# A change to a kernel

A Trainium2 kernel in Tile. Each change is traced through the code before it is run; then its result is given, and at the end why.

## The inputs

From the reference program:

~~~python
kernel_name = 'mk_conv_preact_d2_conv_nchw256_27b024'
~~~

The reference program's inputs, by name, type and shape:

~~~text
x: float32 [8, 256, 64, 64]
L0_conv_w1: float32 [32, 256]
L0_conv_b1: float32 [32]
L0_conv_w2: float32 [32, 256]
L0_conv_b2: float32 [32]
L0_conv_w3: float32 [256, 256]
L0_conv_b3: float32 [256]
L0_conv_bn1_g: float32 [320]
L0_conv_bn1_b: float32 [320]
L0_conv_bn1_m: float32 [320]
L0_conv_bn1_v: float32 [320]
L0_conv_cw1: float32 [32, 320]
L0_conv_bn2_g: float32 [32]
L0_conv_bn2_b: float32 [32]
L0_conv_bn2_m: float32 [32]
L0_conv_bn2_v: float32 [32]
L0_conv_cw2: float32 [288, 32]
L0_conv_cb2: float32 [288]
L1_conv_Wq: float32 [256, 256]
L1_conv_bq: float32 [256]
L1_conv_Wk: float32 [256, 256]
L1_conv_bk: float32 [256]
L1_conv_Wv: float32 [256, 256]
L1_conv_bv: float32 [256]
L1_conv_Wp: float32 [64, 2]
L1_conv_bp: float32 [64]
L1_conv_Wfc: float32 [2304, 256]
L1_conv_w1: float32 [256, 1, 3, 3]
L1_conv_w2: float32 [256, 1, 3, 3]
L1_conv_rate1: float32 []
L1_conv_rate2: float32 []
~~~

## The kernel

This version passes the check below.

~~~python
from contextlib import ExitStack
import numpy as np
import concourse.bass as bass
import concourse.tile as tile
from concourse import mybir
from concourse.masks import make_identity
from concourse._compat import with_exitstack
F32 = mybir.dt.float32
BF16 = mybir.dt.bfloat16
AF = mybir.ActivationFunctionType
ALU = mybir.AluOpType
AX = mybir.AxisListType
PSUM = bass.MemoryType.PSUM
DRAM = bass.MemoryType.DRAM
P = 128
C = 256
NCT = C // P
H = W = 64
HW = H * W
R = 8
BAND = R * W
NB = H // R
GN_EPS = 1e-5
BN_EPS = 1e-5
REL = 32
KK = 9
NQR = P // REL
SR = R // NQR
SHARE = C // REL
PIECE = SR * W
RUN = (SR - 1) * (W + 2) + W
HALF = P // 2
HP = W + 2
HR = R + 2
HEADS = 4
HD = C // HEADS
KA = 7
PAD = KA // 2
WP = W + 2 * PAD
TQ = 8
NT = W // TQ
NQ = TQ * TQ
RP = R + 2 * PAD
KW = TQ + 2 * PAD
NKEY = KW * KW
CHUNK = R * KW
NPROB = 2 * CHUNK
NEG = -1.0e30
TABLES = "natural_log_exp_and_others"
AHEAD = NB + 4
AHEAD0 = AHEAD + NB + 1
STEPS = NCT * NT // 2
TAPS = (((0, 1), (2,)), ((3,), (4,)), ((5,), (6,)), ((7,), (8,))), tuple(((k, k + 1, k + 2), ()) for k in (0, 3, 6))
TAPS_AT = (-1, 1, 3, 5), (0, 2, 4)
PRODUCTS_AT = ((1, 2, 4), (1, 2), (1, 2), (1, 2)), ((7, 14, 10), (9, 17, 13), (12, 20, 16))
CB3, CBQ, CBK, CBP, CWP0, CWP1, CW1, CW2, CBV = 0, 1, 2, 3, 4, 5, 6, 15, 24
NCHAN = 25
PG, PB, PM, PV, PB21, PG2, PB2, PM2, PV2, PCB2 = 0, 3, 6, 9, 12, 13, 14, 15, 16, 17
NPAR = 26
RLOC, RR1, RR2 = 0, WP, WP + 1
NROW = WP + 2
def taps(first, last, i, j):
    r0, r1 = max(first, 1 - i), min(last, H + 1 - i)
    return r0, r1, max(0, 1 - j), min(W, W + 1 - j)
@with_exitstack
def conv_layers_kernel(ctx: ExitStack, tc: tile.TileContext, ins: dict, out: bass.AP):
    nc = tc.nc
    x_in = ins["x"]
    B = x_in.shape[0]
    const = ctx.enter_context(tc.tile_pool(name="const", bufs=1))
    def x_tile(use, b, i):
        bufs = {"xs": 1, "xc": 2, "xr": 2}[use]
        return w0.tile([P, NCT, BAND], F32, tag=use, name=f"{use}_{b}_{i}", bufs=bufs)
    def load_x(b, i, use, t=None):
        t = x_tile(use, b, i) if t is None else t
        nc.sync.dma_start(
            out=t, in_=x_in[b].rearrange("(t p) n -> p t n", p=P)[:, :, i * BAND : (i + 1) * BAND]
        )
        return t
    late = []
    def load(name, shape, src=None, now=True):
        t = const.tile(shape, F32, name=f"c_{name}")
        late.append(lambda: nc.scalar.dma_start(out=t, in_=ins[name] if src is None else src))
        if now:
            late.pop()()
        return t
    nc.scalar.preload_act_table_set(TABLES)
    gmat = load("gmat", [P, P])
    par = load("par", [P, NPAR])
    chan = load("chan", [P, NCT, NCHAN], ins["chan"].rearrange("(t p) n -> p t n", p=P))
    rowp = load("rowp", [P, NROW], ins["rowp"].partition_broadcast(P))
    w12 = load("w12", [P, NCT, 2 * REL], ins["w12"].rearrange("(t p) n -> p t n", p=P))
    w3 = load("w3", [P, NCT, C], ins["w3"].rearrange("(t p) n -> p t n", p=P))
    c1 = load("c1", [P, 3, REL])
    gq = load("gq", [P, P])
    gc = load("gc", [P, NCT, P])
    c2 = load("c2", [P, KK, HALF], now=False)
    wq = load("wq", [P, NCT, C], ins["wq"].rearrange("(t p) n -> p t n", p=P), now=False)
    wk = load("wk", [P, NCT, C], ins["wk"].rearrange("(t p) n -> p t n", p=P), now=False)
    wv = load("wv", [P, NCT, C], ins["wv"].rearrange("(t p) n -> p t n", p=P), now=False)
    wfc_in = ins["wfc"].rearrange("(t p) k n -> p t k n", p=P)
    wfc = load("wfc", [P, NCT, KK - 1, C], wfc_in[:, :, : KK - 1], now=False)
    ident = const.tile([P, P], F32, name="ident")
    make_identity(nc, ident)
    mask = load("mask", [P, NKEY], now=False)
    probs = [const.tile([P, 2, NPROB], F32, name=f"prob_{i}") for i in range(3)]
    x3n = [const.tile([P, R, HP], F32, name=f"x3n_{ct}") for ct in range(NCT)]
    h2n = [const.tile([P, SR, HP], F32, name=f"h2n_{i}") for i in range(2)]
    h2s = const.tile([P, SR, HP], F32, name="h2s")
    for t in probs + x3n + h2n + [h2s]:
        nc.gpsimd.memset(t, 0.0)
    def inverse_root(v):
        nc.scalar.activation(v, v, AF.Ln)
        nc.scalar.activation(v, v, AF.Exp, scale=-0.5)
    def rstd_(out_, var, eps):
        nc.vector.tensor_scalar(out_, var, eps, None, ALU.add)
        inverse_root(out_)
    bn1s = const.tile([P, 3], F32, name="bn1s")
    bn1b = const.tile([P, 3], F32, name="bn1b")
    bn2s = const.tile([P, 1], F32, name="bn2s")
    bn2b = const.tile([P, 1], F32, name="bn2b")
    for s, t, g, b_, m, v, n, p in (
        (bn1s, bn1b, PG, PB, PM, PV, 3, P),
        (bn2s, bn2b, PG2, PB2, PM2, PV2, 1, P),
    ):
        rstd_(s, par[:p, v : v + n], BN_EPS)
        nc.vector.tensor_mul(s, s, par[:p, g : g + n])
        nc.vector.tensor_mul(t, s, par[:p, m : m + n])
        nc.vector.tensor_sub(t, par[:p, b_ : b_ + n], t)
    bq = const.tile([P, NCT], F32, name="bq")
    for ct in range(NCT):
        nc.vector.tensor_scalar(bq[:, ct : ct + 1], chan[:, ct, CBQ : CBQ + 1], HD**-0.5, None, ALU.mult)
    rate1, rate2 = rowp[:, RR1 : RR1 + 1], rowp[:, RR2 : RR2 + 1]
    bv = const.tile([P, NCT], F32, name="bv")
    for ct in range(NCT):
        nc.vector.tensor_mul(bv[:, ct : ct + 1], chan[:, ct, CBV : CBV + 1], rate1)
    loc = rowp[:, RLOC : RLOC + WP]
    pecol = const.tile([P, W], F32, name="pecol")
    perow = const.tile([P, WP], F32, name="perow")
    nc.vector.tensor_scalar(
        pecol, loc[:, PAD : PAD + W], chan[:, 0, CWP0 : CWP0 + 1], chan[:, 0, CBP : CBP + 1], ALU.mult, ALU.add
    )
    nc.vector.tensor_scalar(perow, loc, chan[:, 0, CWP1 : CWP1 + 1], None, ALU.mult)
    stat = ctx.enter_context(tc.tile_pool(name="stat", bufs=2))
    w0 = ctx.enter_context(tc.tile_pool(name="l0", bufs=2))
    w1 = ctx.enter_context(tc.tile_pool(name="l1", bufs=2))
    ps = ctx.enter_context(tc.tile_pool(name="ps", bufs=1, space=PSUM))
    dram = ctx.enter_context(tc.tile_pool(name="dram", bufs=3 * NB, space=DRAM))
    def layer1_loads():
        last = w1.tile([P, NCT, 1, C], F32, tag="oc", name="last", bufs=1)
        for f in late:
            f()
        nc.scalar.dma_start(out=last, in_=wfc_in[:, :, KK - 1 :])
        def first():
            nc.vector.tensor_scalar(wv, wv, rate1, None, ALU.mult)
        def difference(kt):
            nc.vector.tensor_sub(wfc[:, kt], wfc[:, kt], last[:, kt].to_broadcast([P, KK - 1, C]))
        return [first, lambda: difference(0), lambda: difference(1)]
    class Image:
        def __init__(self):
            self.x2, self.x3, self.x3q, self.xg, self.xc, self.x1 = {}, {}, {}, {}, {}, {}
            self.yp, self.vc, self.vd, self.vt, self.xr, self.pe = {}, {}, {}, {}, {}, {}
            self.qb, self.kb, self.hid, self.sums = {}, {}, {}, {}
    images = [Image() for b in range(B)]
    place, later = [0], []
    def after(n, f):
        later.append((place[0] + n, f))
    def advance():
        place[0] += 1
        ready = [f for p, f in later if p <= place[0]]
        later[:] = [d for d in later if d[0] > place[0]]
        for f in ready:
            f()
    def gn_affine(sts, means, name, done):
        n = len(sts)
        mv = stat.tile([P, n, 2], F32, name=f"mv_{name}", tag=f"mv{n}")
        for ct, st in enumerate(sts):
            nc.vector.bn_aggr(mv[:, ct, :], st)
        mean, var = mv[:, :, 0], mv[:, :, 1]
        gm, d, sc, bi = (stat.tile([P, n], F32, name=f"{v}_{name}", tag=f"{v}{n}") for v in ("gm", "d", "sc", "bi"))
        def group_means(v, k):
            pg = ps.tile([P, n], F32, name=f"pg_{name}_{k}", tag="gen", bufs=4)
            nc.tensor.matmul(pg, means, v, start=True, stop=True)
            return pg
        def a1():
            pg = group_means(mean, 0)
            after(2, lambda: a2(pg))
        def a2(pg):
            nc.vector.tensor_copy(gm, pg)
            for ct in range(n):
                c = slice(ct, ct + 1)
                nc.vector.tensor_scalar(d[:, c], pg[:, c], mean[:, c], None, ALU.subtract)
                nc.vector.tensor_scalar(d[:, c], d[:, c], d[:, c], var[:, c], ALU.mult, ALU.add)
            after(5, a3)
        def a3():
            pg = group_means(d, 1)
            after(2, lambda: a4(pg))
        def a4(pg):
            nc.vector.tensor_scalar(sc, pg, GN_EPS, None, ALU.add)
            after(2, a5)
        def a5():
            inverse_root(sc)
            after(4, a6)
        def a6():
            for ct in range(n):
                c = slice(ct, ct + 1)
                nc.vector.tensor_scalar(bi[:, c], gm[:, c], sc[:, c], -1.0, ALU.mult, ALU.mult)
            done(sc, bi)
        after(3, a1)
    def first_stats(b, i, use="xs", t=None, n=9):
        im = images[b]
        if i == 0:
            im.st0 = stat.tile([P, NCT, NB, 6], F32, tag="st", name=f"st0_{b}")
        x = load_x(b, i, use, t)
        def take():
            for ct in range(NCT):
                nc.vector.bn_stats(im.st0[:, ct, i, :], x[:, ct, :])
        after(n, take)
        return x
    def scaled_weights(b):
        im = images[b]
        def scale(sc, bi):
            im.w12s = w0.tile([P, NCT, 2 * REL], F32, tag="w12s", name=f"w12s_{b}", bufs=1)
            im.w3s = w0.tile([P, NCT, C], F32, tag="w3s", name=f"w3s_{b}", bufs=1)
            for kt in range(NCT):
                nc.scalar.activation(im.w12s[:, kt], w12[:, kt], AF.Copy, scale=sc[:, kt : kt + 1])
                nc.scalar.activation(im.w3s[:, kt], w3[:, kt], AF.Copy, scale=sc[:, kt : kt + 1])
            after(5, lambda: through(bi))
        def through(bi):
            pb = ps.tile([P, 1 + NCT], F32, tag="gen", name=f"pb_{b}", bufs=4)
            for m, to, w in ((0, 0, w12), (0, 64, w12), (1, 0, w3[:, :, :P]), (2, 0, w3[:, :, P:])):
                for kt in range(NCT):
                    nc.tensor.matmul(
                        pb[to : to + w.shape[2], m : m + 1], w[:, kt], bi[:, kt : kt + 1],
                        start=(kt == 0), stop=(kt == NCT - 1),
                    )
            after(2, lambda: biases(pb))
        def biases(pb):
            im.bias = w0.tile([P, 1 + NCT], F32, tag="bias", name=f"bias_{b}")
            nc.vector.tensor_add(im.bias[:, 0:1], pb[:, 0:1], par[:, PB21 : PB21 + 1])
            for ct in range(NCT):
                nc.vector.tensor_add(
                    im.bias[:, 1 + ct : 2 + ct], pb[:, 1 + ct : 2 + ct], chan[:, ct, CB3 : CB3 + 1]
                )
        gn_affine([im.st0[:, ct] for ct in range(NCT)], gmat, f"a{b}", scale)
    def small_maps(b, i, home):
        im = images[b]
        p12 = home[:, 2 * P :].rearrange("p (r c) -> p r c", r=R // 2)
        for kt in range(NCT):
            for u in range(2):
                nc.tensor.matmul(
                    p12[64 * u : 64 * u + 64], im.w12s[:, kt, :],
                    im.xc[i][:, kt, u * BAND // 2 : (u + 1) * BAND // 2],
                    start=(kt == 0), stop=(kt == NCT - 1),
                )
        im.x2[i] = w0.tile([P, HR, W], F32, tag="x2", name=f"x2_{b}_{i}", bufs=2)
        return lambda u: write_maps(b, i, p12, u)
    def write_maps(b, i, p12, half):
        im = images[b]
        t, bias = im.x2[i], im.bias
        for u in half:
            r, o = u * R // 2, 64 * u
            for q, (dst, src) in enumerate(((1, 0), (0, 0), (0, 1))):
                n = W - (q != 1)
                nc.scalar.activation(
                    t[32 * q : 32 * q + 32, r + 1 : r + 1 + R // 2, dst : dst + n],
                    p12[o : o + 32, :, src : src + n], AF.Identity, bias=bias[o : o + 32, 0:1],
                )
            nc.scalar.activation(
                t[96:128, r : r + R // 2, :], p12[o + 32 : o + 64], AF.Identity, bias=bias[o + 32 : o + 64, 0:1]
            )
        if half[-1] == 0:
            return
        nc.gpsimd.tensor_copy(t[0:32, 1 : 1 + R, 0:1], t[0:32, 1 : 1 + R, 2:3])
        nc.gpsimd.tensor_copy(t[64:96, 1 : 1 + R, W - 1 : W], t[64:96, 1 : 1 + R, W - 3 : W - 2])
        if i == 0:
            nc.gpsimd.tensor_copy(t[0:96, 0, :], t[0:96, 2, :])
        else:
            nc.gpsimd.tensor_copy(t[0:96, 0, :], im.x2[i - 1][0:96, R, :])
            nc.gpsimd.tensor_copy(im.x2[i - 1][0:96, R + 1, :], t[0:96, 1, :])
        if i == NB - 1:
            nc.gpsimd.tensor_copy(t[0:96, R + 1, :], t[0:96, R - 1, :])
    def value_maps(b, i, mt, alone):
        im = images[b]
        if mt == 0:
            im.x3[i] = dram.tile([C, R, HP], F32, tag="x3", name=f"x3_{b}_{i}")
        p3 = ps.tile([P, BAND], F32, tag="gen", name=f"p3_{b}_{i}_{mt}", bufs=4)
        for kt in range(NCT):
            nc.tensor.matmul(
                p3, im.w3s[:, kt, mt * P : (mt + 1) * P], im.xc[i][:, kt, :],
                start=(kt == 0), stop=(kt == NCT - 1),
            )
        p3 = p3.rearrange("p (r c) -> p r c", r=R)
        bias = im.bias[:, 1 + mt : 2 + mt]
        if b == 0 and i < 2:
            nc.vector.tensor_scalar(x3n[mt][:, :, 1 : 1 + W], p3, bias, None, ALU.add)
        else:
            nc.scalar.activation(x3n[mt][:, :, 1 : 1 + W], p3, AF.Identity, bias=bias)
        queue = nc.scalar if alone else nc.sync
        queue.dma_start(out=im.x3[i][mt * P : (mt + 1) * P], in_=x3n[mt])
    def values_by_group(b, i):
        im = images[b]
        t = im.x3q[i] = w0.tile([P, SHARE, SR + 2, HP], F32, tag="x3q", name=f"x3q_{b}_{i}", bufs=2)
        x3 = {j: im.x3[j].rearrange("(g s) r c -> g s r c", s=SHARE) for j in range(max(i - 1, 0), min(i + 2, NB))}
        for q in range(NQR):
            d = t[q * REL : (q + 1) * REL]
            lo, hi = max(q * SR - 1, 0), min(q * SR + SR + 1, R)
            nc.sync.dma_start(out=d[:, :, lo - q * SR + 1 : hi - q * SR + 1], in_=x3[i][:, :, lo:hi])
            if q == 0 and i == 0:
                nc.gpsimd.memset(d[:, :, 0], 0.0)
            elif q == 0:
                nc.sync.dma_start(out=d[:, :, 0], in_=x3[i - 1][:, :, R - 1])
            if q == NQR - 1 and i == NB - 1:
                nc.gpsimd.memset(d[:, :, SR + 1], 0.0)
            elif q == NQR - 1:
                nc.sync.dma_start(out=d[:, :, SR + 1], in_=x3[i + 1][:, :, 0])
    def x_by_group(b, i, alone):
        tag, pool = ("ex", w1) if alone else ("xg", w0)
        t = pool.tile([P, SHARE, SR, W], F32, tag=tag, name=f"xg_{b}_{i}", bufs=3 if alone else 2)
        images[b].xg[i] = t
        nc.sync.dma_start(out=t.rearrange("p s r c -> p (s r c)"), in_=ins["xg"][b, i])
    def hidden_maps(b, i, alone, gap):
        im = images[b]
        hids = []
        h2 = h2n[i % 2][:, :, :W]
        def hidden(t):
            n = P if t == 0 else 96
            tag, bufs = ("hid", 2) if alone or t < 2 else ("xs", 1)
            hid = w0.tile([P, R, W], F32, tag=tag, name=f"hid_{b}_{i}_{t}", bufs=bufs)
            nc.scalar.activation(
                hid[:n], im.x2[i][:n, t : t + R, :], AF.Relu, bias=bn1b[:n, t : t + 1], scale=bn1s[:n, t : t + 1]
            )
            hids.append(hid)
        def conv(home, first, last, start, stop):
            ph = home[:, 2 * P : 3 * P].rearrange("p (r c) -> p r c", r=SR)
            for t in range(first, last):
                n = P if t == 0 else 96
                for q in range(NQR):
                    nc.tensor.matmul(
                        ph[q * REL : (q + 1) * REL], c1[:n, t], hids[t][:n, q * SR : (q + 1) * SR],
                        start=(t == start), stop=(t == stop),
                    )
            return ph
        def relu(v):
            for a, z in ((0, HALF), (HALF, 0)):
                o, z = slice(a, a + HALF), slice(z, z + HALF)
                nc.scalar.activation(h2s[o, :, :W], v[z], AF.Relu, bias=bn2b[z], scale=bn2s[z])
            nc.scalar.activation(h2, v, AF.Relu, bias=bn2b, scale=bn2s)
        def inner(home):
            ph = conv(home, 0, 3, 0, 2)
            after(1, lambda: relu(ph))
        hidden(0)
        after(3 if alone else 5, lambda: hidden(1))
        if alone:
            home = ps.tile([P, 4 * P], F32, tag="acc", name=f"ph_{b}_{i}")
            after(7, lambda: conv(home, 0, 2, 0, 2))
            after(8, lambda: hidden(2))
            after(12, lambda: after(gap, lambda ph=conv(home, 2, 3, 0, 2): relu(ph)))
        else:
            after(18, lambda: hidden(2))
        return [inner]
    def tap_weights(b, i, u, alone, at):
        im = images[b]
        lots = TAPS[alone][u]
        ks = [k for lot in lots for k in lot]
        n = len(ks)
        pws = [
            ps.tile([P, len(lot), SR * HP], F32, tag="gen", name=f"pw_{b}_{i}_{u}_{r}", bufs=4)
            for r, lot in enumerate(lots) if lot
        ]
        side = [slice(0, HALF), slice(HALF, P)]
        for m in range(len(lots[0])):
            for q in range(2):
                for r, lot in enumerate(lots):
                    if m < len(lot):
                        h2 = (h2n[i % 2] if q == r else h2s)[side[r]].rearrange("p r c -> p (r c)")
                        nc.tensor.matmul(pws[r][side[q], m], c2[side[r], lot[m]], h2, start=True, stop=True)
        weights = [pw[:, m] for pw, lot in zip(pws, lots) for m in range(len(lot))]
        def product(j):
            k = ks[j]
            if alone and j == n - 1:
                prod = w1.tile([P, NCT, RP, W], F32, tag="yp", name=f"prod_{b}_{i}_{k}", bufs=3)
                prod = prod.rearrange("p t r c -> p (t r c)")[:, : SHARE * SR * HP]
                prod = prod.rearrange("p (s n) -> p s n", s=SHARE)
            else:
                prod = w0.tile([P, SHARE, SR * HP], F32, tag="prod", name=f"prod_{b}_{i}_{k}", bufs=3)
            at = k // 3 * HP + k % 3
            nc.vector.scalar_tensor_tensor(
                prod[:, :, :RUN], weights[j][:, :RUN].unsqueeze(1).to_broadcast([P, SHARE, RUN]),
                par[:, PCB2 + k : PCB2 + k + 1],
                im.x3q[i].rearrange("p s r c -> p s (r c)")[:, :, at : at + RUN], ALU.add, ALU.mult,
            )
            if alone and j == n - 1:
                after(9, lambda: gather(prod))
            else:
                nc.gpsimd.tensor_add(im.xg[i], im.xg[i], rows(prod))
            if k == KK - 2 + (not alone):
                if alone:
                    after(15, combine)
                after(16 if alone else 7, take)
        def rows(v):
            return v.rearrange("p s (r c) -> p s r c", c=HP)[..., :W]
        def gather(prod):
            if u == 0:
                im.part = score_tile(f"sum_{b}_{i}").rearrange("p t (s r c) -> p t s r c", r=SR, c=W)
            for t in range(2):
                nc.tensor.matmul(
                    im.part[:, t], ident, rows(prod)[:, t * SHARE // 2 : (t + 1) * SHARE // 2],
                    start=(u == 0), stop=(u == KK // n - 1),
                )
        def combine():
            x = im.xg[i].rearrange("p s r c -> p (s r c)")
            nc.vector.tensor_add(x, im.part.rearrange("p t s r c -> p (t s r c)"), x)
        def take():
            x = im.xg[i]
            if i == 0:
                im.st1 = stat.tile([P, 2 * NB, 6], F32, tag="st1", name=f"st1_{b}")
            for t in range(2):
                v = x[:, t * SHARE // 2 : (t + 1) * SHARE // 2].rearrange("p s r c -> p (s r c)")
                nc.vector.bn_stats(im.st1[:, 2 * i + t, :], v)
            im.x1[i] = dram.tile([NQR, NCT, P, PIECE], F32, tag="x1", name=f"x1_{b}_{i}")
            if alone:
                after(9, lambda: keep(nc.scalar))
            else:
                keep(nc.sync)
        def keep(queue):
            queue.dma_start(
                out=im.x1[i].rearrange("q t (g s) n -> (q t g) (s n)", s=SHARE),
                in_=im.xg[i].rearrange("p s r c -> p (s r c)"),
            )
        for j in range(n):
            after(at[j], lambda j=j: product(j))
    def norm_rows(b):
        im = images[b]
        def keep(sc, bi):
            both = stat.tile([P, 2], F32, name=f"both_{b}", tag="both")
            nc.vector.tensor_copy(both[:, 0:1], sc)
            nc.vector.tensor_copy(both[:, 1:2], bi)
            after(3, lambda: by_channel(both))
        def by_channel(both):
            pg = ps.tile([P, NCT, 2], F32, tag="gen", name=f"pgc_{b}", bufs=4)
            for ct in range(NCT):
                nc.tensor.matmul(pg[:, ct], gc[:, ct], both, start=True, stop=True)
            after(2, lambda: take(pg))
        def take(pg):
            im.aff = stat.tile([P, NCT, 2], F32, name=f"aff_{b}", tag="aff")
            nc.vector.tensor_copy(im.aff, pg)
        gn_affine([im.st1], gq, f"b{b}", keep)
    def load_x1(b, i, ct, to, queue):
        queue.dma_start(
            out=to.rearrange("p (q n) -> p q n", q=NQR),
            in_=images[b].x1[i].rearrange("q t p n -> t p q n")[ct],
        )
    def load_rows(b, i, queue):
        im = images[b]
        yp = im.yp[i] = w1.tile([P, NCT, RP, W], F32, tag="yp", name=f"yp_{b}_{i}", bufs=3)
        def rows(at, j, q, first, last):
            v = yp[:, :, at : at + (last - first) // W].rearrange("p t r c -> p t (r c)")
            queue.dma_start(out=v, in_=im.x1[j][q].rearrange("t p n -> p t n")[:, :, first:last])
        for ct in range(NCT):
            load_x1(b, i, ct, yp[:, ct, PAD : PAD + R].rearrange("p r c -> p (r c)"), queue)
        if i:
            rows(0, i - 1, NQR - 2, PIECE - W, PIECE)
            rows(1, i - 1, NQR - 1, 0, PIECE)
        if i < NB - 1:
            rows(PAD + R, i + 1, 0, 0, PIECE)
            rows(PAD + R + SR, i + 1, 1, 0, W)
    def normalise(b, i, ct):
        im = images[b]
        v = im.yp[i][:, ct, PAD if i == 0 else 0 : PAD + R if i == NB - 1 else RP]
        nc.scalar.activation(v, v, AF.Identity, bias=im.aff[:, ct, 1:2], scale=im.aff[:, ct, 0:1])
    def strided(v, at, *dims):
        return bass.AP(v.tensor, v.offset + at, [v.ap[0], *dims])
    def value_rows(j):
        first, last = (PAD, R + 1) if j == 0 else (0, R) if j < NB else (R - 1, R + PAD)
        return first, last, first if j < NB else 0
    def values(b, j, half):
        im = images[b]
        if half == 0:
            tag, bufs = ("ex", 3) if (b, j) == (0, 1) else ("vc", 1)
            im.vc[j] = w1.tile([P, R // 2, C], F32, tag=tag, name=f"vc_{b}_{j}", bufs=bufs)
        vc, yp = im.vc[j], im.yp[min(j, NB - 1)]
        first, last, _ = value_rows(j)
        pv = ps.tile([P, 2, C], F32, tag="gen", name=f"pv_{b}_{j}_{half}", bufs=4)
        for g in range(2):
            r = first + 4 * half + 2 * g
            if r >= last:
                break
            for kt in range(NCT):
                nc.tensor.matmul(
                    pv[:, g], yp[:, kt, r : r + 2].rearrange("p r c -> p (r c)"), wv[:, kt],
                    start=(kt == 0), stop=(kt == NCT - 1),
                )
            n = g + 1
        def take():
            nc.scalar.copy(vc[:, 2 * half : 2 * half + n], pv[:, :n])
        return take
    def store_values(b, j):
        im = images[b]
        vc = im.vc[j]
        vd = im.vd[j] = dram.tile([R + 1, WP, C], F32, tag="v", name=f"vd_{b}_{j}")
        first, last, at = value_rows(j)
        count = (last - first) // 2
        for p in range(2):
            to = vd[at + p : at + p + 2 * count - 1 : 2, PAD : PAD + W]
            nc.sync.dma_start(out=to.rearrange("u c n -> c u n"), in_=vc[p * W : (p + 1) * W, :count])
        for d in range(1, PAD + 1):
            for to, c in ((PAD - d, d), (PAD + W - 1 + d, W - 1 - d)):
                o = vd[at : at + 2 * count, to].rearrange("(u p) n -> p u n", p=2)
                nc.sync.dma_start(out=o, in_=vc[c : c + W + 1 : W, :count])
    def mirror_rows(b, j):
        vd = images[b].vd[j]
        for d in range(1, PAD + 1):
            to, at = (PAD - d, PAD + d) if j == 0 else (PAD + d, PAD - d)
            nc.sync.dma_start(out=vd[to], in_=vd[at])
    def value_tile(b, j, u):
        im = images[b]
        vd = im.vd[j]
        vt = im.vt[j, u] = w1.tile([CHUNK, 2, C], F32, tag="vt", name=f"vt_{b}_{j}_{u}", bufs=11)
        at, n = (0, R) if j < NB else (1, 2 * PAD)
        for g in range(2):
            c0 = (2 * u + g) * TQ
            nc.sync.dma_start(out=vt[: n * KW, g], in_=vd[at : at + n, c0 : c0 + KW])
    def new_keys(i):
        return 2 * PAD if i else PAD, PAD + R if i == NB - 1 else KW
    def position(b, i):
        first, last = new_keys(i)
        n, a = last - first, i * R + first
        pe = images[b].pe[i] = w1.tile([P, KW - PAD, W], F32, tag="pe", name=f"pe_{b}_{i}", bufs=1)
        if b:
            nc.sync.dma_start(out=pe[:, :n], in_=kept[i])
            return
        nc.gpsimd.tensor_add(
            pe[:, :n],
            pecol.unsqueeze(1).to_broadcast([P, n, W]),
            perow[:, a : a + n].unsqueeze(2).to_broadcast([P, n, W]),
        )
        kept[i] = dram.tile([P, n, W], F32, tag=f"pe{i}", name=f"pe_{i}", bufs=1)
        after(9, lambda: nc.sync.dma_start(out=kept[i], in_=pe[:, :n]))
    kept = {}
    def key_block(b, i, ct):
        im = images[b]
        if (i, ct) not in im.kb:
            kb = im.kb[i, ct] = w1.tile([P, KW, WP], F32, tag="kb", name=f"kb_{b}_{i}_{ct}", bufs=3)
            if i:
                nc.gpsimd.tensor_copy(kb[:, : 2 * PAD], im.kb[i - 1, ct][:, R:])
    def queries(b, i, ct):
        im = images[b]
        nm = f"{b}_{i}_{ct}"
        key_block(b, i, ct)
        qb = im.qb[i, ct] = w1.tile([P, NT, TQ, TQ], F32, tag="qb", name=f"qb_{nm}")
        pq = ps.tile([P, R, W], F32, tag="gen", name=f"pq_{nm}", bufs=4)
        for kt in range(NCT):
            nc.tensor.matmul(
                pq, wq[:, kt, ct * P : (ct + 1) * P], im.yp[i][:, kt, PAD : PAD + R],
                start=(kt == 0), stop=(kt == NCT - 1),
            )
        nc.scalar.activation(
            qb.rearrange("p t r c -> p r t c"), pq.rearrange("p r (t c) -> p r t c", c=TQ),
            AF.Identity, bias=bq[:, ct : ct + 1], scale=HD**-0.5,
        )
    def keys(b, i, ct):
        im = images[b]
        first, last = new_keys(i)
        key_block(b, i, ct)
        kb, pe = im.kb[i, ct], im.pe[i]
        bk = chan[:, ct, CBK : CBK + 1]
        pieces = []
        for a in range(first, last, R):
            n = min(R, last - a)
            pk = ps.tile([P, R, W], F32, tag="gen", name=f"pk_{b}_{i}_{ct}_{a}", bufs=4)
            for kt in range(NCT):
                nc.tensor.matmul(
                    pk[:, :n], wk[:, kt, ct * P : (ct + 1) * P], im.yp[i][:, kt, a : a + n],
                    start=(kt == 0), stop=(kt == NCT - 1),
                )
            pieces.append((a, n, pk))
        def finish():
            for a, n, pk in pieces:
                nc.vector.scalar_tensor_tensor(
                    kb[:, a : a + n, PAD : PAD + W], pk[:, :n], bk, pe[:, a - first : a - first + n],
                    ALU.add, ALU.add,
                )
                for d in range(1, PAD + 1):
                    src = (W, n), (W - 1 - 2 * d, 2)
                    nc.vector.scalar_tensor_tensor(
                        strided(kb, a * WP + PAD - d, (WP, n), (W - 1 + 2 * d, 2)), strided(pk, d, *src), bk,
                        strided(pe, (a - first) * W + d, *src), ALU.add, ALU.add,
                    )
            if i in (0, NB - 1):
                after(2, reflect)
        def reflect():
            for d in range(1, PAD + 1):
                to, at = (PAD - d, PAD + d) if i == 0 else (last - 1 + d, last - 1 - d)
                nc.scalar.copy(kb[:, to], kb[:, at])
        return finish
    half = [slice(0, HD), slice(HD, P)]
    turn = [0]
    def score_tile(nm):
        return ps.tile([P, 2, 512], F32, tag="sco", name=f"sco_{nm}")
    def scores(b, i, ct, m, sco):
        im = images[b]
        qb, kb = im.qb[i, ct], im.kb[i, ct]
        for t in range(2):
            for h in range(2):
                c0 = (2 * m + t) * TQ
                nc.tensor.matmul(
                    score_of(sco, h, m)[half[t]], qb[half[h], 2 * m + t].rearrange("p r c -> p (r c)"),
                    kb[half[h], :, c0 : c0 + KW], start=True, stop=True,
                )
    def score_of(sco, h, m):
        return sco[:, h, m % 2 * NKEY : (m % 2 + 1) * NKEY]
    def masked(nm, m, sco):
        prob = probs[turn[0] % len(probs)]
        turn[0] += 1
        nmax = w1.tile([P, 2], F32, tag="nmax", name=f"nmax_{nm}", bufs=4)
        for h in range(2):
            nc.vector.tensor_tensor_reduce(
                prob[:, h, :NKEY], score_of(sco, h, m), mask, -1.0, 3.0e38, ALU.add, ALU.min, nmax[:, h : h + 1]
            )
        return prob, nmax
    def exponentials(nm, prob, nmax):
        tot = w1.tile([P, 2], F32, tag="tot", name=f"tot_{nm}", bufs=4)
        for h in range(2):
            nc.scalar.activation(
                prob[:, h, :NKEY], prob[:, h, :NKEY], AF.Exp, bias=nmax[:, h : h + 1], scale=-1.0,
                accum_out=tot[:, h : h + 1],
            )
        return tot
    def probabilities(prob, tot):
        nc.vector.reciprocal(tot, tot)
        for h in range(2):
            nc.scalar.activation(prob[:, h, :NKEY], prob[:, h, :NKEY], AF.Copy, scale=tot[:, h : h + 1])
    def transposed(nm, prob):
        ptp = ps.tile([CHUNK, 2, 2, P], F32, tag="gen", name=f"ptp_{nm}", bufs=4)
        for h in range(2):
            for ch in range(2):
                nc.tensor.transpose(ptp[:, h, ch], prob[:, h, ch * CHUNK : (ch + 1) * CHUNK], ident)
        pt = w1.tile([CHUNK, 2, 2, P], F32, tag="pt", name=f"pt_{nm}")
        nc.scalar.copy(pt, ptp)
        return pt
    def weighted_values(b, i, ct, m, pt, po):
        im = images[b]
        po = po[:, m % 2]
        for t in range(2):
            for ch in range(2):
                n = min(R, WP - (i + ch) * R) * KW
                for h in range(2):
                    nc.tensor.matmul(
                        po[half[h], :, t * TQ : (t + 1) * TQ],
                        im.vt[i + ch, m][:n, t, (2 * ct + h) * HD : (2 * ct + h + 1) * HD],
                        pt[:n, h, ch, t * NQ : (t + 1) * NQ],
                        start=(ch == 0), stop=(ch == 1),
                    )
        return po
    def small_tile(nm):
        return ps.tile([P, 4 * P], F32, tag="small", name=f"small_{nm}")
    def weigh_steps(steps, home):
        po = home[:, : 2 * P].rearrange("p (s r c) -> p s r c", s=2, r=R)
        return [(a, weighted_values(*a, pt, po)) for a, pt in steps]
    def add_values(b, i, ct, m, po):
        x = images[b].xr[i][:, ct].rearrange("p (r c) -> p r c", r=R)[:, :, 2 * m * TQ : 2 * (m + 1) * TQ]
        nc.vector.scalar_tensor_tensor(x, po, bv[:, ct : ct + 1], x, ALU.add, ALU.add)
    def depthwise_begin(b, i, ct):
        im = images[b]
        r0 = i * R
        nm = f"{b}_{i}_{ct}"
        yp = im.yp[i]
        lo, hi = (r0 + 1 if i else 0), min(r0 + R + 1, H)
        hid = im.hid[i, ct] = w1.tile([P, R + 2, W], F32, tag="hid1", name=f"hid1_{nm}", bufs=3)
        if i:
            nc.scalar.copy(hid[:, 0:2], im.hid[i - 1, ct][:, R : R + 2])
        for ra0, rb0 in ((lo, lo + 1), (lo + 1, hi)) if i == 0 else ((lo, hi),):
            acc = ps.tile([P, R, W], F32, tag="acc", name=f"acc1_{nm}_{ra0}")
            nc.scalar.activation(
                acc[:, : rb0 - ra0], yp[:, ct, PAD + ra0 - r0 : PAD + rb0 - r0], AF.Copy,
                scale=chan[:, ct, CW1 + 4 : CW1 + 5],
            )
            def tap(k, acc=acc, ra0=ra0, rb0=rb0):
                ra, rb, ca, cb = taps(ra0, rb0, k // 3, k % 3)
                o = acc[:, ra - ra0 : rb - ra0, ca:cb]
                dr, dc = k // 3 - 1 + PAD - r0, k % 3 - 1
                nc.vector.scalar_tensor_tensor(
                    o, yp[:, ct, ra + dr : rb + dr, ca + dc : cb + dc],
                    chan[:, ct, CW1 + k : CW1 + k + 1], o, ALU.mult, ALU.add,
                )
            def relu(acc=acc, ra0=ra0, rb0=rb0):
                nc.scalar.activation(hid[:, ra0 - r0 + 1 : rb0 - r0 + 1, :], acc[:, : rb0 - ra0], AF.Relu)
            ks = [k for k in range(KK) if k != 4 and taps(ra0, rb0, k // 3, k % 3)[0] < taps(ra0, rb0, k // 3, k % 3)[1]]
            if rb0 < hi:
                for k in ks:
                    tap(k)
                relu()
        return [lambda k=k: tap(k) for k in ks], relu
    def depthwise_middle(b, i, ct):
        r0 = i * R
        hid = images[b].hid[i, ct]
        acc = ps.tile([P, R, W], F32, tag="acc", name=f"acc2_{b}_{i}_{ct}")
        nc.scalar.activation(acc, hid[:, 1 : R + 1, :], AF.Copy, scale=chan[:, ct, CW2 + 4 : CW2 + 5])
        def tap(k):
            ra, rb, ca, cb = taps(r0, r0 + R, k // 3, k % 3)
            o = acc[:, ra - r0 : rb - r0, ca:cb]
            dr, dc = k // 3 - r0, k % 3 - 1
            nc.vector.scalar_tensor_tensor(
                o, hid[:, ra + dr : rb + dr, ca + dc : cb + dc],
                chan[:, ct, CW2 + k : CW2 + k + 1], o, ALU.mult, ALU.add,
            )
        return [lambda k=k: tap(k) for k in range(KK) if k != 4], acc
    def depthwise_end(b, i, ct, acc):
        oc = w1.tile([P, BAND], F32, tag="oc", name=f"oc_{b}_{i}_{ct}", bufs=1)
        nc.scalar.activation(oc, acc.rearrange("p r c -> p (r c)"), AF.Copy, scale=rate2)
        return oc
    def branch_weights(b, i, ct, m, j, ex):
        pf = ps.tile([P, R, W], F32, tag="gen", name=f"pf_{b}_{i}_{ct}_{m}_{j}", bufs=4)
        for kt in range(NCT):
            nc.tensor.matmul(
                pf, wfc[:, kt, 2 * m + j, ct * P : (ct + 1) * P],
                images[b].yp[i][:, kt, PAD : PAD + R],
                start=(kt == 0), stop=(kt == NCT - 1),
            )
        nc.scalar.activation(ex[:, j].rearrange("p (r c) -> p r c", r=R), pf, AF.Exp)
    def dynamic_sum(b, i, ct, ex, oc):
        tot = w1.tile([P, BAND], F32, tag="tots", name=f"tot_{b}_{i}_{ct}", bufs=1)
        xr = images[b].xr[i]
        engine = nc.vector if (b, i, ct) == (B - 1, NB - 1, NCT - 1) else nc.gpsimd
        engine.tensor_add(tot, ex[:, 1], ex[:, 0])
        def limit():
            engine.tensor_scalar(tot, tot, 1.0, 1.0e37, ALU.add, ALU.min)
        late = 2 if (i, ct) == (NB - 1, 0) else 0
        if late:
            after(5, limit)
        else:
            limit()
        rec = w1.tile([P, BAND // 2], F32, tag="rec", name=f"rec_{b}_{i}_{ct}", bufs=1)
        def quotient(u):
            v = tot[:, u * BAND // 2 : (u + 1) * BAND // 2]
            nc.vector.reciprocal(rec, v)
            after(1, lambda: engine.tensor_mul(v, v, rec))
        def weigh():
            engine.tensor_mul(oc, oc, tot)
            engine.tensor_add(xr[:, ct], xr[:, ct], oc)
            if ct == NCT - 1:
                after(6, store)
        def store():
            nc.sync.dma_start(
                out=out[b].rearrange("(t p) n -> p t n", p=P)[:, :, i * BAND : (i + 1) * BAND], in_=xr
            )
        after(9 + late, lambda: quotient(0))
        after(13 + late // 2, lambda: quotient(1))
        after(15 + late // 2, weigh)
    def beside(g, s):
        b, i = divmod(g, NB)
        bn, inx = divmod(g + 1, NB)
        head, mid, end = [], [], []
        early = i in (0, NB - 1)
        if g >= 0:
            if s == 2:
                mid.append(lambda: keys(b, i, 1) if early else queries(b, i, 1))
            if s == 3 and early:
                head.append(lambda: queries(b, i, 1))
            if s == 3 and not early:
                head.append(lambda: keys(b, i, 1))
        edge = inx in (0, NB - 1)
        if 0 <= g + 1 < B * NB:
            if s == 5 - edge:
                mid.append(lambda: position(bn, inx))
            if s == 6:
                mid.append(lambda: keys(bn, inx, 0) if edge else queries(bn, inx, 0))
            if s == 7:
                head.append(lambda: queries(bn, inx, 0) if edge else keys(bn, inx, 0))
        made = [(b, i + 2, (4, 5))] if g >= 0 and i < NB - 1 else []
        if i == NB - 1 and 0 <= b + 1 < B:
            made = [(b + 1, 0, (3, 4)), (b + 1, 1, (5, 7 if g >= 0 else 6))]
        for bb, j, d in made:
            if s in d and (j < NB or s == d[0]):
                mid.append(lambda bb=bb, j=j, d=d: values(bb, j, d.index(s)))
            if s == d[1]:
                end.append(lambda bb=bb, j=j: store_values(bb, j))
            if s == d[1] + 1 and j in (0, NB):
                end.append(lambda bb=bb, j=j: mirror_rows(bb, j))
            if s == 7 and j != 1:
                for u in range(NT // 2):
                    end.append(lambda bb=bb, j=j, u=u: value_tile(bb, j, u))
        if g >= 0 and i == 0 and s in (0, 2):
            for u in (s, s + 1):
                mid.append(lambda u=u: value_tile(b, 1, u))
        nxt = [(b, i + 2, 0)] if g > 0 and i + 2 < NB else [(0, 2, 5)] if g == -1 else []
        if i == NB - 1 and 0 <= b + 1 < B:
            nxt += [(b + 1, 0, 0), (b + 1, 1, 2)]
        for bb, ii, d in nxt:
            if s == d:
                queue = nc.sync if d < 5 else nc.scalar
                end.append(lambda bb=bb, ii=ii, queue=queue: load_rows(bb, ii, queue))
            if s in (d + 1, d + 2):
                end.append(lambda bb=bb, ii=ii, d=d: normalise(bb, ii, s - d - 1))
        alone = g < 0
        if 0 <= g + AHEAD < B * NB:
            bq_, iq = divmod(g + AHEAD, NB)
            if alone and s == 0:
                mid.append(lambda: small_maps(bq_, iq, small_tile(f"{bq_}_{iq}"))((0, 1)))
            if s == (2 if alone else 0):
                (mid if alone else end).append(lambda: value_maps(bq_, iq, 0, alone))
            if s == (3 if alone else 1):
                mid.append(lambda: value_maps(bq_, iq, 1, alone))
        if 0 <= g + AHEAD - 1 < B * NB and s == (2 if alone else 1):
            bh, ih = divmod(g + AHEAD - 1, NB)
            def hidden():
                parts = hidden_maps(bh, ih, alone, 4 if g < -1 else 8)
                if not alone:
                    convs.extend(parts)
            end.append(hidden)
        for gt, st in ((g, s), (g + 1, s - STEPS)):
            front = gt < -1
            if 0 <= gt + AHEAD - 2 < B * NB and st in TAPS_AT[front]:
                u = TAPS_AT[front].index(st)
                end.append(
                    lambda gt=gt, u=u, front=front: tap_weights(
                        *divmod(gt + AHEAD - 2, NB), u, front, PRODUCTS_AT[front][u]
                    )
                )
        return head, mid, end
    def steer(g, s):
        b, i = divmod(g, NB)
        if s == (2 if g >= 0 else 3) and i == NB - 2 and 0 <= b + 1 < B:
            norm_rows(b + 1)
        n = g + AHEAD + 1
        if s == 2 and n % NB == 0 and 0 < n < B * NB:
            scaled_weights(n // NB)
        if s == (3 if g < -1 else 2) and g + AHEAD0 < B * NB:
            first_stats(*divmod(g + AHEAD0, NB), n=15 if g >= -1 else 40 if g > -AHEAD else 60)
        if s == 5 and 0 <= g + 1 < B * NB:
            bn, inx = divmod(g + 1, NB)
            xr = images[bn].xr[inx] = x_tile("xr", bn, inx)
            for ct in range(NCT):
                load_x1(bn, inx, ct, xr[:, ct], nc.sync)
        if s == (0 if g < 0 else 4) and 0 <= g + 1 + AHEAD < B * NB:
            bn, inx = divmod(g + 1 + AHEAD, NB)
            if inx not in images[bn].xc:
                images[bn].xc[inx] = load_x(bn, inx, "xc")
        if s == 5 and 0 <= g - 1 + AHEAD < B * NB:
            values_by_group(*divmod(g - 1 + AHEAD, NB))
        if s == 4 and 0 <= g - 1 + AHEAD < B * NB:
            x_by_group(*divmod(g - 1 + AHEAD, NB), g < -2)
    with tc.manual_schedule():
        for i, use in enumerate(("xc", "xc", "xr", "xr", "xs", None, None, None)):
            t = None
            if use is None:
                t = w1.tile([P, NCT, RP, W], F32, tag="yp", name=f"x_{i}", bufs=3)
                t = t.rearrange("p t r c -> p t (r c)")[:, :, :BAND]
            x = first_stats(0, i, use, t)
            if use == "xc":
                images[0].xc[i] = x
            advance()
        for r in range(NB, AHEAD0 - AHEAD):
            first_stats(*divmod(r, NB))
        for _ in range(10):
            advance()
        scaled_weights(0)
        for _ in range(32):
            advance()
        for n, f in zip((10, 40, 70), layer1_loads()):
            after(n, f)
        pending, before, conv, convs, maps = [], None, None, [], []
        for g in range(-AHEAD, B * NB):
            b, i = divmod(g, NB)
            for s in range(STEPS):
                ct, m = divmod(s, NT // 2)
                head, mid, end = beside(g, s)
                if s == 1:
                    mid, maps = maps + mid, []
                steer(g, s)
                if g >= 0:
                    nm = f"{b}_{i}_{ct}_{m}"
                    weighted = []
                    if m % 2 == 0:
                        sco = score_tile(nm)
                        for e in range(2):
                            scores(b, i, ct, m + e, sco)
                        small = small_tile(nm)
                        weighted, pending = weigh_steps(pending, small), []
                        if s == 0 and g + AHEAD < B * NB:
                            write = small_maps(*divmod(g + AHEAD, NB), small)
                            mid.append(lambda write=write: write((0,)))
                            maps.append(lambda write=write: write((1,)))
                        if s == 6 and convs:
                            convs.pop()(small)
                        if before is not None:
                            pending.append((before[:-1], transposed(nm, before[-1])))
                    prob, nmax = masked(nm, m, sco) if m % 2 == 0 else odd
                    for a, po in weighted:
                        add_values(*a, po)
                ahead = [f() for f in head]
                if g >= 0:
                    tot = exponentials(nm, prob, nmax)
                advance()
                for f in ahead:
                    if f:
                        f()
                if g >= 0:
                    ex, exb = w1.tile([P, 2, BAND], F32, tag="ex", name=f"ex_{nm}", bufs=3), ex if m else None
                    branch_weights(b, i, ct, m, 0, ex)
                    if m % 2:
                        pending.append((before[:-1], transposed(nm, before[-1])))
                    if m in (0, 2):
                        todo = list(conv[0])
                    for _ in range(1 + m % 2):
                        todo.pop(0)()
                advance()
                if g >= 0:
                    probabilities(prob, tot)
                rest = [f() for f in mid]
                advance()
                for f in rest:
                    if f:
                        f()
                if g >= 0:
                    for _ in range(2 if m % 2 == 0 else len(todo)):
                        todo.pop(0)()
                    before = (b, i, ct, m, prob)
                advance()
                if g >= 0:
                    branch_weights(b, i, ct, m, 1, ex)
                    if exb is not None:
                        after(4, lambda ex=ex, exb=exb: nc.gpsimd.tensor_add(ex, ex, exb))
                    if m == 1:
                        conv[1]()
                        conv = depthwise_middle(b, i, ct)
                    if m == NT // 2 - 1:
                        oc = depthwise_end(b, i, ct, conv[1])
                        after(4, lambda a=(b, i, ct, ex, oc): dynamic_sum(*a))
                if s % 4 == 3 and 0 <= (g * NCT + ct + 1) < B * NB * NCT:
                    gn, cn = divmod(g * NCT + ct + 1, NCT)
                    conv = depthwise_begin(*divmod(gn, NB), cn)
                advance()
                for f in end:
                    f()
                if g >= 0 and m % 2 == 0:
                    odd = masked(f"{b}_{i}_{ct}_{m + 1}", m + 1, sco)
                advance()
        for last in (before, None):
            for a, po in weigh_steps(pending, small_tile(f"end{last is None}")):
                add_values(*a, po)
            pending = [] if last is None else [(last[:-1], transposed("end", last[-1]))]
        for _ in range(40):
            advance()
def _layout(inputs):
    a = {k.replace("L0_conv_", "a_").replace("L1_conv_", "b_"): np.asarray(v) for k, v in inputs.items()}
    f = np.float32
    arr = {"x": a["x"].reshape(a["x"].shape[0], C, HW)}
    quarters = arr["x"].reshape(-1, REL, SHARE, NB, NQR, PIECE)
    arr["xg"] = quarters.transpose(0, 3, 4, 1, 2, 5).reshape(-1, NB, P, SHARE * PIECE)
    arr["w12"] = np.concatenate([a["a_w2"].T, a["a_w1"].T], axis=1)
    arr["w3"] = a["a_w3"].T
    def branch(v):
        o = np.zeros((P, 3) + v.shape[1:], f)
        u = v[REL:].reshape((REL, 3, 3) + v.shape[1:])
        o[:96] = np.moveaxis(u, 2, 0).reshape((96, 3) + v.shape[1:])
        o[96:, 0] = v[:REL]
        return o
    arr["c1"] = branch(a["a_cw1"].T)
    quarter = np.tile(np.eye(REL, dtype=f) / NQR, (NQR, 1))
    arr["gq"] = np.tile(quarter, (1, NQR))
    arr["gc"] = np.repeat(quarter, SHARE, axis=1).reshape(P, NCT, P)
    par = np.zeros((P, NPAR), f)
    for at, n in ((PG, "g"), (PB, "b"), (PM, "m"), (PV, "v")):
        par[:, at : at + 3] = branch(a[f"a_bn1_{n}"])
    par[:, PB21] = np.concatenate([a["a_b2"], a["a_b1"]] * 2)
    for at, n in ((PG2, "g"), (PB2, "b"), (PM2, "m"), (PV2, "v")):
        par[:, at] = np.tile(a[f"a_bn2_{n}"], NQR)
    par[:, PCB2 : PCB2 + KK] = np.tile(a["a_cb2"].reshape(REL, KK), (NQR, 1))
    arr["par"] = par
    c2 = a["a_cw2"].reshape(REL, KK, REL).transpose(2, 1, 0)
    arr["c2"] = np.zeros((P, KK, HALF), f)
    for q in range(NQR):
        o = q * REL % HALF
        arr["c2"][q * REL : (q + 1) * REL, :, o : o + REL] = c2
    chan = np.zeros((C, NCHAN), f)
    chan[:, CB3] = a["a_b3"]
    chan[:, CBQ] = a["b_bq"]
    chan[:, CBK] = a["b_bk"]
    chan[:, CBV] = a["b_bv"]
    chan[:, CBP] = np.tile(a["b_bp"], HEADS)
    chan[:, CWP0 : CWP0 + 2] = np.tile(a["b_Wp"], (HEADS, 1))
    chan[:, CW1 : CW1 + KK] = a["b_w1"].reshape(C, KK)
    chan[:, CW2 : CW2 + KK] = a["b_w2"].reshape(C, KK)
    arr["chan"] = chan
    arr["wq"], arr["wk"], arr["wv"] = a["b_Wq"].T, a["b_Wk"].T, a["b_Wv"].T
    arr["wfc"] = a["b_Wfc"].reshape(C, KK, C)[:, [0, 1, 2, 3, 5, 6, 7, 8, 4]].transpose(2, 1, 0)
    loc = np.pad(np.linspace(-1.0, 1.0, W, dtype=f), PAD, mode="reflect")
    arr["rowp"] = np.concatenate(
        [loc, a["b_rate1"].reshape(1), a["b_rate2"].reshape(1)]
    )
    arr["gmat"] = np.kron(np.eye(P // 8, dtype=f), np.full((8, 8), 0.125, f))
    q, k = np.arange(NQ), np.arange(NKEY)
    dr = k[None] // KW - q[:, None] // TQ
    dc = k[None] % KW - q[:, None] % TQ
    inside = (dr >= 0) & (dr < KA) & (dc >= 0) & (dc < KA)
    arr["mask"] = np.tile(np.where(inside, 0.0, NEG).astype(f), (2, 1))
    return {n: np.ascontiguousarray(v) for n, v in arr.items()}
def kernel(**inputs):
    import concourse.bacc as bacc
    from concourse.bass_utils import run_bass_kernel_spmd
    arrays = _layout(inputs)
    nc = bacc.Bacc("TRN2", target_bir_lowering=False, num_devices=1)
    aps = {
        n: nc.dram_tensor(f"in_{n}", a.shape, mybir.dt.from_np(a.dtype), kind="ExternalInput").ap()
        for n, a in arrays.items()
    }
    shape = arrays["x"].shape
    out = nc.dram_tensor("out_x", shape, F32, kind="ExternalOutput").ap()
    with tile.TileContext(nc) as tc:
        conv_layers_kernel(tc, aps, out)
    r = run_bass_kernel_spmd(nc, [{f"in_{n}": a for n, a in arrays.items()}], core_ids=[0])
    return r.results[0]["out_x"].reshape(shape[0], C, H, W)
~~~

## The check

Each version is built for the chip and then run in the instruction-level simulator with its race detector on. The run must end, and the outputs must be finite and agree with the reference within bounds. A version can fail by a data race, a semaphore race, a deadlock, NaN or inf, wrong values, a read of memory that it has not written, or a refusal by the build. The simulator fills memory that was never written with NaN and refuses most reads of bytes that still belong to an earlier tile. Tile gives a tile its slot at its first write; tiles of one tag take their slots in the order in which the code first writes them, while other ready work may be reordered; a deadlock over slots is found when the kernel is built.

## Change 1, to the kernel above

~~~diff
--- before.py
+++ after.py
@@ -89,7 +89,7 @@
     par = load("par", [P, NPAR])
     chan = load("chan", [P, NCT, NCHAN], ins["chan"].rearrange("(t p) n -> p t n", p=P))
     rowp = load("rowp", [P, NROW], ins["rowp"].partition_broadcast(P))
-    w12 = load("w12", [P, NCT, 2 * REL], ins["w12"].rearrange("(t p) n -> p t n", p=P))
+    w12 = load("w12", [P, NCT, 4 * REL], ins["w12"].rearrange("(t p) n -> p t n", p=P))
     w3 = load("w3", [P, NCT, C], ins["w3"].rearrange("(t p) n -> p t n", p=P))
     c1 = load("c1", [P, 3, REL])
     gq = load("gq", [P, P])
@@ -200,7 +200,7 @@
             after(2, a5)
         def a5():
             inverse_root(sc)
-            after(4, a6)
+            after(7, a6)
         def a6():
             for ct in range(n):
                 c = slice(ct, ct + 1)
@@ -209,10 +209,10 @@
         after(3, a1)
     def first_stats(b, i, use="xs", t=None, n=9):
         im = images[b]
-        if i == 0:
-            im.st0 = stat.tile([P, NCT, NB, 6], F32, tag="st", name=f"st0_{b}")
         x = load_x(b, i, use, t)
         def take():
+            if i == 0:
+                im.st0 = stat.tile([P, NCT, NB, 6], F32, tag="st", name=f"st0_{b}", bufs=1)
             for ct in range(NCT):
                 nc.vector.bn_stats(im.st0[:, ct, i, :], x[:, ct, :])
         after(n, take)
@@ -223,15 +223,15 @@
             im.w12s = w0.tile([P, NCT, 2 * REL], F32, tag="w12s", name=f"w12s_{b}", bufs=1)
             im.w3s = w0.tile([P, NCT, C], F32, tag="w3s", name=f"w3s_{b}", bufs=1)
             for kt in range(NCT):
-                nc.scalar.activation(im.w12s[:, kt], w12[:, kt], AF.Copy, scale=sc[:, kt : kt + 1])
+                nc.scalar.activation(im.w12s[:, kt], w12[:, kt, : 2 * REL], AF.Copy, scale=sc[:, kt : kt + 1])
                 nc.scalar.activation(im.w3s[:, kt], w3[:, kt], AF.Copy, scale=sc[:, kt : kt + 1])
             after(5, lambda: through(bi))
         def through(bi):
             pb = ps.tile([P, 1 + NCT], F32, tag="gen", name=f"pb_{b}", bufs=4)
-            for m, to, w in ((0, 0, w12), (0, 64, w12), (1, 0, w3[:, :, :P]), (2, 0, w3[:, :, P:])):
+            for m, w in enumerate((w12, w3[:, :, :P], w3[:, :, P:])):
                 for kt in range(NCT):
                     nc.tensor.matmul(
-                        pb[to : to + w.shape[2], m : m + 1], w[:, kt], bi[:, kt : kt + 1],
+                        pb[:, m : m + 1], w[:, kt], bi[:, kt : kt + 1],
                         start=(kt == 0), stop=(kt == NCT - 1),
                     )
             after(2, lambda: biases(pb))
@@ -826,9 +826,10 @@
         n = g + AHEAD + 1
         if s == 2 and n % NB == 0 and 0 < n < B * NB:
             scaled_weights(n // NB)
-        if s == (3 if g < -1 else 2) and g + AHEAD0 < B * NB:
-            first_stats(*divmod(g + AHEAD0, NB), n=15 if g >= -1 else 40 if g > -AHEAD else 60)
-        if s == 5 and 0 <= g + 1 < B * NB:
+        if s == (6 if g < 2 - AHEAD else 3 if g < -1 else 2) and g + AHEAD0 < B * NB:
+            first_stats(*divmod(g + AHEAD0, NB), n=15 if g >= -1 else 28 if g == 1 - AHEAD else 40)
+        first = g == -1
+        if s == 5 + first and 0 <= g + 1 < B * NB:
             bn, inx = divmod(g + 1, NB)
             xr = images[bn].xr[inx] = x_tile("xr", bn, inx)
             for ct in range(NCT):
@@ -837,7 +838,7 @@
             bn, inx = divmod(g + 1 + AHEAD, NB)
             if inx not in images[bn].xc:
                 images[bn].xc[inx] = load_x(bn, inx, "xc")
-        if s == 5 and 0 <= g - 1 + AHEAD < B * NB:
+        if s == 5 - first and 0 <= g - 1 + AHEAD < B * NB:
             values_by_group(*divmod(g - 1 + AHEAD, NB))
         if s == 4 and 0 <= g - 1 + AHEAD < B * NB:
             x_by_group(*divmod(g - 1 + AHEAD, NB), g < -2)
@@ -949,7 +950,7 @@
     arr = {"x": a["x"].reshape(a["x"].shape[0], C, HW)}
     quarters = arr["x"].reshape(-1, REL, SHARE, NB, NQR, PIECE)
     arr["xg"] = quarters.transpose(0, 3, 4, 1, 2, 5).reshape(-1, NB, P, SHARE * PIECE)
-    arr["w12"] = np.concatenate([a["a_w2"].T, a["a_w1"].T], axis=1)
+    arr["w12"] = np.concatenate([a["a_w2"].T, a["a_w1"].T] * 2, axis=1)
     arr["w3"] = a["a_w3"].T
     def branch(v):
         o = np.zeros((P, 3) + v.shape[1:], f)
~~~

### Trace

1. The hunks, in order.
 - `w12` grows from `[P, 2, 64]` to `[P, 2, 128]` fp32 in pool `const`, 512 bytes more per partition.
 - `after(4, a6)` becomes `after(7, a6)`, delaying the last stage of every `gn_affine`.
 - `st0` is now made inside `take()`, and tag `st` goes from the pool's 2 slots to `bufs=1`.
 - The `w12s` scaling reads `w12[:, kt, : 2 * REL]`; `through` uses three 128-column products in place of two at partitions 0 and 64 plus two wide ones.
 - `steer` moves `first_stats` to s=6 for g < 2 - AHEAD and changes its delays.
 - At g = -1 the `xr` load moves to s=6 and `values_by_group` to s=4.
 - `_layout` duplicates the concatenated w12 columns.

2. Width of `w12`. The host makes `[a_w2.T, a_w1.T] * 2` on axis 1, so (256, 128); rearranged by `(t p) n` it is `[128, 2, 128]`, equal to the tile. The stationary operand `w[:, kt]` is `[128, 128]` and the moving one `[128, 1]`, so the output `pb[:, m : m + 1]` covers 128 partitions. Partitions 64 to 127 receive w2, w1 again, as the two old products gave. `im.w12s[:, kt]` is 64 wide and so is the `: 2 * REL` slice.

3. PSUM flags in `through`. Do three start/stop groups in one bank disturb each other? They run one after another: m=0 with kt=0,1, then m=1, then m=2. Clearing the written-bits leaves data alone, as the Trainium skill's PSUM page states, and column 0 is complete before m=1 starts. Nothing accumulates there again, so the sums survive.

4. The delay in `gn_affine`. From the call: a1 +3, a2 +5, a3 +10, a4 +12, a5 +14, a6 +21. `scaled_weights(0)` is called at place 18, so `scale` runs at 39, `through` at 44, `biases` at 46; the 32 advances reach 50. For a later image the call is at s=2. A step has 6 advances, so biases fall at 12 + 28 = 40 of the 48 in one g, before the next g uses them at s=0. `norm_rows(0)` at g=-2, s=3 gives `aff` at 18 + 26 = 44, before g=-1, s=1 normalises. The ordering holds.

5. The `st` tag, image 0. In the opening loop, i=0 is called at place 0 and its `take` is due at 9; i=7 is called at place 7 and due at 16. So st0_0 is created at 9 and filled by eight pairs of `bn_stats` at places 9 to 16. Since the takes run in order, i=0 makes the tile before i=1 uses it.

6. The `st` tag, image 1. `for r in range(NB, AHEAD0 - AHEAD)` runs with NB=8, AHEAD=12, AHEAD0=21, so r=8 only: `first_stats(1, 0)`. That indexes `images[1]`, and the passing version runs this line, so B is at least 2. It is called at place 8 with the default n=9, due at 17. The ten following advances go from 9 to 18, so this `take` runs at place 17.

7. Is st0_0 finished with by then? Its only reader is `nc.vector.bn_aggr(mv[:, ct, :], st)` in `gn_affine`, reached from `scaled_weights(0)`. That call stands after the ten advances, at place 18. So the code writes st0_1 with `nc.vector.bn_stats` at place 17, one place before `bn_aggr` reads st0_0 at 18. Both are VectorE instructions.

8. What this does with one slot. With two slots, st0_1 took the second. With `bufs=1`, the first `bn_stats` of st0_1 needs the slot of st0_0, whose release depends on both `bn_aggr` instructions. In code order those follow the blocked `bn_stats` on the same engine, and the Trainium skill's PSUM page calls the VectorE queue strict FIFO. So the write waits for a release that can only come from instructions behind it. Could the scheduler lift `bn_aggr` ahead? It would be ready work, but the body sits in `with tc.manual_schedule():` and places each instruction by counted `advance()` calls, which points to code order being kept. The body of `manual_schedule` is not printed, so a rescue by reordering is not wholly excluded.

9. Does creating the tile inside `take` relieve that? The slot is taken at the first write, which was place 17 before as well; the move changes only the `tile()` call. It closes nothing.

10. Later images under `bufs=1`. `scaled_weights(1)` runs at g=-5, s=2. Image 1's last call, r=15, is at g=-6, s=3 with n=40; seven steps are 42 advances, so its take precedes the aggregation. If there is an image 2, r=16 is called at g=-5, s=3, after that aggregation. The fault is confined to the change from image 0 to image 1.

11. The `first_stats` move. At g=-12, r=9 is called at 36 and due at 76; at g=-11, r=10 is called at 84 and due at 112; at g=-10, r=11 is called at 114 and due at 154. Each of these loads of the one `xs` slot follows the previous take in code, so these waits point backwards.

12. The g=-1 swap. `values_by_group` at s=4 handles index 10 and reads `x3` up to index 11. `value_maps` for index 11 runs in `mid` at s=2 and s=3, so both stores are issued earlier and the tile dependency covers them. `x3q` for index 10 is used from s=7. `xr` loaded at s=6 is first needed at g=0.

13. Space. `w12` adds 512 bytes and the lost `st` slot returns 2*8*6*4 = 384. The growth is small.

14. Weighing. Arithmetic, shapes and the moved loads hold. The single `st` slot is asked for at place 17 while its holder's readers are issued at 18 on the same in-order engine. The forecast is a cycle over the slot, found at build; the remaining doubt is whether the scheduler may move `bn_aggr` forward.

Verdict before the run: it deadlocks (chance of passing: 24 in 100).

### Result

The version deadlocked.

~~~text
DeadlockException: Deadlock detected!
Tile xs_1_1_259 (needed by I-260, InstDMACopy from kernel.py::76) is waiting for a slot of tag 'xs' of pool 'l0' (bufs=1); all of that tag's slots are held by xs_1_0_162.
Tile st0_1_181 (needed by I-182, InstBNStats from kernel.py::217) is waiting for a slot of tag 'st' of pool 'stat' (bufs=1); all of that tag's slots are held by st0_0_164.
If the tiles on a line above must be live at the same time, raise bufs= for their tag or give some of them another tag.
  line 1012, in kernel: with tile.TileContext(nc) as tc:
~~~

## Trying a fix

Steps 7 and 8 found this: I-182, the first write of `st0_1_181`, waits for `st0_0_164`, whose `bn_aggr` comes later. The `xs_1_1_259` line follows: `xs_1_0_162` awaits that blocked `bn_stats`. The repair must put image 1's first `take` after place 18, keeping `bufs=1`.

~~~diff
--- before.py
+++ after.py
@@ -854,5 +854,5 @@
             advance()
         for r in range(NB, AHEAD0 - AHEAD):
-            first_stats(*divmod(r, NB))
+            first_stats(*divmod(r, NB), n=12)
         for _ in range(10):
             advance()
~~~

Called at place 8, the `take` now falls at 20, after `scaled_weights(0)` has written both `bn_aggr` at 18, so `st0_1` waits only on earlier code. Its `xs` tile is then read well before r=9 asks for that slot at place 86. Image 2, if present, already starts after image 1's aggregation. The remaining risks are the net 128 bytes of space and a fault hidden behind the deadlock; both look small. Chance of passing: 88 in 100.

The patched version passed the check.

The run confirms that the later `take` removes the slot cycle and that the change's other hunks pass together with it; no run tested any hunk alone, and the patched version was not run on a chip. The patch cures the fault. It keeps `bufs=1` and gives up only the earlier place of one `take`, so `xs` is held three places longer. By the printed places, the later images need no such delay.

## Why change 1 failed

The deciding rule is that a write may wait for a slot as long as nothing that must free the slot waits in turn for that write. Here the holder's last readers stand behind the write on the same engine: the code's order, with both sides on `nc.vector`, and the build's message show it. A reader that is merely later in the code does no harm: the `nc.sync` load of `xs_1_0`, called at place 8, waits for the `take` of `xs_0_4` at place 13, and the patched version passes with it. In the passing kernel the `stat` pool's `bufs=2` gave the next image's statistics a slot of their own, so the early call was harmless.

On a chip. The build stops while the instructions are being ordered, so no program exists and nothing reaches a chip.

The trace in hindsight. Steps 5 to 8 decided it, and they hold when recounted.

Step 8 rested on an unprinted body: "The body of `manual_schedule` is not printed". The build's message settles that doubt, since no reordering rescued the write. The trace did not foresee the `xs` line, which is a consequence of the same cycle. Step 11's claim that the moved `xs` loads point backwards fits the patched version, which passes with those lines unchanged. The patched version also keeps the `w12` products, the `a6` delay and the g = -1 swap, so the conclusions of steps 2 to 4 and 12 agree with its passing in the simulator.

To carry over. When a tag loses slots in a manually scheduled kernel, count the place of the next tile's first write against the last read of the tile that holds its slot, including calls issued early for the next image. A read that comes later deadlocks if it is queued behind that write or depends on it.
